# A change to a kernel

A Trainium2 kernel in Tile for eight cores. Each change is traced through the code before it is run; then its result is given, and at the end why.

## The inputs

From the reference program:

~~~python
kernel_name = 'mk_seq_preln_d1_jaxref_r8_52768e'
~~~

The reference program's inputs, by name, type and shape, before any split over the cores:

~~~text
L0_attn_x: bfloat16 [2, 1024, 128]
L0_attn_Wq: bfloat16 [128, 128]
L0_attn_bq: bfloat16 [128]
L0_attn_Wk: bfloat16 [128, 128]
L0_attn_bk: bfloat16 [128]
L0_attn_Wv: bfloat16 [128, 128]
L0_attn_bv: bfloat16 [128]
L0_attn_Wp: bfloat16 [128, 128]
L0_attn_bp: bfloat16 [128]
L0_attn_rel_bias_table: bfloat16 [32, 16]
L0_ffn_Wr: bfloat16 [128, 8]
L0_ffn_norm_w: bfloat16 [8, 128]
L0_ffn_Wg: bfloat16 [8, 128, 256]
L0_ffn_Wu: bfloat16 [8, 128, 256]
L0_ffn_Wd: bfloat16 [8, 256, 128]
L0_ffn_f_norm: bfloat16 [128]
L0_ffn_fWg: bfloat16 [128, 64]
L0_ffn_fWu: bfloat16 [128, 64]
L0_ffn_fWd: bfloat16 [64, 128]
~~~

## The kernel

This version passes the check below.

~~~python
import math
import ml_dtypes
import numpy as np
import concourse.bass as bass
from concourse import mybir
from concourse.kernels.custom_comms.mesh import tile_mesh_einops_device
F32 = mybir.dt.float32
FR = mybir.dt.float32r
BF = mybir.dt.bfloat16
AF = mybir.ActivationFunctionType
OP = mybir.AluOpType
GROUPS = [list(range(8))]
SCALE = 1.0 / math.sqrt(8.0)
NEAR = 240
def input_shard_spec():
    cols = ("core_b", "hbm")
    return {
        "L0_attn_x": ("core_a", None, None),
        "L0_attn_Wq": (None, cols),
        "L0_attn_Wk": (None, cols),
        "L0_attn_Wv": (None, cols),
        "L0_attn_bq": (cols,),
        "L0_attn_bk": (cols,),
        "L0_attn_rel_bias_table": (None, cols),
    }
def _bucket(n):
    n = np.maximum(n, 0)
    ns = np.maximum(n, 1).astype(np.float32)
    big = 16 + (np.log(ns / np.float32(16)) / np.float32(math.log(8.0)) * np.float32(16)).astype(np.int32)
    return np.where(n < 16, n, np.minimum(big, 31))
def _constants():
    bf = ml_dtypes.bfloat16
    inv = (1.0 / 10000.0 ** (np.arange(0, 8, 2, dtype=np.float32) / np.float32(8))).astype(np.float32)
    fr = np.arange(1024, dtype=np.float32)[:, None] * inv[None, :]
    fr = np.concatenate([fr, fr], -1)
    cos = np.cos(fr.astype(np.float64)).astype(np.float32)
    sin = np.sin(fr.astype(np.float64)).astype(np.float32)
    sin[:, :4] *= -1
    cs = np.concatenate([cos, sin], 1).reshape(8, 128, 16).transpose(1, 0, 2).copy()
    eye = np.eye(128, dtype=np.float32)
    p = np.arange(128)
    lstrict = (p[:, None] < p[None]).astype(np.float32)
    b = p // 64
    a_lt = (b[:, None] < b[None]).astype(np.float32)
    a_le = (b[:, None] <= b[None]).astype(np.float32)
    smask = np.tril(np.ones((8, 8), np.float32), -1)
    d = np.arange(128 + NEAR) - 127
    oh = np.zeros((33, d.size), np.float32)
    for k, dd in enumerate(d):
        if dd < 0:
            oh[32, k] = 1
        else:
            oh[int(_bucket(np.array(dd))), k] = 1
    f0 = np.concatenate([np.zeros((128, 64), np.float32), eye * (p < 64)], 1)
    f1 = np.concatenate([eye * (p >= 64), np.zeros((128, 64), np.float32)], 1)
    c2 = np.concatenate([eye[::-1], lstrict, a_lt, a_le, f0, f1], 1).astype(bf)
    return cs, eye, eye.astype(bf), c2, smask, oh.astype(bf)
def kernel(tc, ins, outs):
    with tc.manual_schedule():
        _body(tc, ins, outs)
def _body(tc, ins, outs):
    nc = tc.nc
    cs_np, eye_np, c1_np, c2_np, smask_np, oh_np = _constants()
    c_cs = nc.inline_tensor(cs_np, name="c_cs")
    c_eye = nc.inline_tensor(eye_np, name="c_eye")
    c_1 = nc.inline_tensor(c1_np, name="c_1")
    c_2 = nc.inline_tensor(c2_np, name="c_2")
    c_sm = nc.inline_tensor(smask_np, name="c_sm")
    c_oh = nc.inline_tensor(oh_np, name="c_oh")
    scr = nc.dram_tensor("toep", [4, 128 + NEAR], BF, kind="Internal")
    A = lambda n: ins["L0_attn_" + n]
    M = lambda n: ins["L0_ffn_" + n]
    x = A("x")
    out = outs[0]
    V, S, G, T = nc.vector, nc.scalar, nc.gpsimd, nc.tensor
    AX = mybir.AxisListType.X
    with (
        tc.sbuf_pool(name="const", bufs=1) as cp,
        tc.sbuf_pool(name="work", bufs=1) as wk,
        tc.sbuf_pool(name="pbuf", bufs=8) as pp,
        tc.sbuf_pool(name="act", bufs=3) as ap_,
        tc.psum_pool(name="psc", bufs=3) as psc,
        tc.psum_pool(name="ppv", bufs=1) as ppv,
        tc.psum_pool(name="pms", bufs=1) as pms,
    ):
        xn_ = [wk.tile([128, 4, 128], BF, name=f"x{v}") for v in range(2)]
        xsrc = lambda v: x[0, 512 * v:512 * v + 512, :].rearrange("(j p) c -> p j c", p=128)
        ident = cp.tile([128, 128], BF, name="ident")
        w = cp.tile([128, 96], BF, name="w")
        taug = cp.tile([33, 4], BF, name="taug")
        t31 = cp.tile([1, 4], BF, name="t31")
        oh = cp.tile([33, 128 + NEAR], BF, name="oh")
        bqk = cp.tile([128, 64], BF, name="bqk")
        cs = cp.tile([128, 8, 16], F32, name="cs")
        c2 = cp.tile([128, 768], BF, name="c2")
        rev_t = cp.tile([128, 128], BF, name="rev_t")
        rev = rev_t[:]
        lstr, a_lt, a_le = (c2[:, 128 * k:128 * k + 128] for k in range(3))
        sel = lambda v, b: c2[:, 384 + 192 * v + 64 * (1 - b):384 + 192 * v + 64 * (1 - b) + 128]
        nc.scalar.dma_start(out=ident[:], in_=c_1[:, :])
        nc.sync.dma_start(out=xn_[0][:], in_=xsrc(0))
        for k, n in enumerate(("Wq", "Wk", "Wv")):
            nc.sync.dma_start(out=w[:, 32 * k:32 * k + 32], in_=A(n)[:, :])
        nc.scalar.dma_start(out=oh[:], in_=c_oh[:, :])
        G.memset(taug[32:33, :], -30000.0)
        G.dma_start(out=taug[0:32, :], in_=A("rel_bias_table")[:, :])
        nc.sync.dma_start(out=cs[:], in_=c_cs[:, :, :])
        G.dma_start(out=t31[:], in_=A("rel_bias_table")[31:32, :])
        nc.sync.dma_start(out=bqk[:, 0:32], in_=A("bq")[:].unsqueeze(0).to_broadcast([128, 32]))
        nc.sync.dma_start(out=bqk[:, 32:64], in_=A("bk")[:].unsqueeze(0).to_broadcast([128, 32]))
        nc.sync.dma_start(out=xn_[1][:], in_=xsrc(1))
        nc.sync.dma_start(out=rev_t[:], in_=c_2[:, 0:128])
        avg = cp.tile([128, 128], BF, name="avg")
        V.memset(avg[:], 1.0 / 128)
        warm = cp.tile([1, 1], F32, name="warm")
        V.memset(warm[:], 0.0)
        S.activation(out=warm[:], in_=warm[:], func=AF.Exp)
        ones = cp.tile([1, 128], BF, name="ones")
        V.memset(ones[:], 1.0)
        mones = cp.tile([1, 128], BF, name="mones")
        V.memset(mones[:], -1.0)
        Qn = wk.tile([128, 8, 4, 32], BF, name="Qn")
        Kn = wk.tile([128, 8, 4, 32], BF, name="Kn")
        V.memset(Qn[:].rearrange("p j a c -> p (j a) c")[:, :, 24:32], 0.0)
        V.memset(Kn[:].rearrange("p j a c -> p (j a) c")[:, :, 24:32], 0.0)
        Vx = cp.tile([128, 8, 4, 36], FR, name="Vx")
        pwe = cp.tile([128, 8], F32, name="pwe")
        G.memset(pwe[:], -0.5)
        pwe3 = cp.tile([128, 3], F32, name="pwe3")
        G.memset(pwe3[:, 0:2], -0.5)
        G.memset(pwe3[:, 2:3], 0.5)
        ebase = cp.tile([128, 8], F32, name="ebase")
        G.memset(ebase[:], math.e)
        G.memset(Vx[:].bitcast(F32), 0.0)
        v0 = Vx[:].bitcast(F32)
        G.memset(bass.AP(tensor=v0.tensor, offset=v0.offset + 32, ap=[v0.ap[0], [144, 8], [37, 4]]), 1.0)
        vfr = Vx[:]
        wc = wk.tile([128, 96], F32, name="wc")
        whl = cp.tile([128, 2, 96], BF, name="whl")
        def centre():
            wm = pms.tile([128, 96], F32, name="wm", tag="ms")
            T.matmul(wm[:], lhsT=avg[:], rhs=w[:], start=True, stop=True)
            V.tensor_tensor(out=wc[:], in0=w[:], in1=wm[:], op=OP.subtract)
            V.tensor_copy(out=whl[:, 0, :], in_=wc[:])
            V.tensor_tensor(out=whl[:, 1, :], in0=wc[:], in1=whl[:, 0, :], op=OP.subtract)
        QT = cp.tile([128, 1024], BF, name="QT")
        KT = cp.tile([128, 1024], BF, name="KT")
        xT = wk.tile([128, 8, 128], BF, name="xT")
        L = [dict(), dict()]
        def ln_stats(v):
            d = L[v]
            st = wk.tile([128, 4, 6], F32, name=f"st{v}")
            for j in range(4):
                V.bn_stats(out=st[:, j, :], in_=xn_[v][:, j, :])
            dm = wk.tile([128, 4], F32, name=f"dm{v}")
            sv = wk.tile([128, 4], F32, name=f"sv{v}")
            rs = wk.tile([128, 4], F32, name=f"rs{v}")
            V.tensor_tensor(out=dm[:], in0=st[:, :, 1], in1=st[:, :, 4], op=OP.subtract)
            V.tensor_tensor(out=sv[:], in0=st[:, :, 2], in1=st[:, :, 5], op=OP.add)
            V.tensor_tensor(out=dm[:], in0=dm[:], in1=dm[:], op=OP.mult)
            V.tensor_scalar(out=sv[:], in0=sv[:], scalar1=1.0 / 128, scalar2=1e-5, op0=OP.mult, op1=OP.add)
            V.scalar_tensor_tensor(out=sv[:], in0=dm[:], scalar=0.25, in1=sv[:], op0=OP.mult, op1=OP.add)
            G.tensor_tensor(out=rs[:], in0=sv[:], in1=pwe[:, 0:4], op=OP.pow)
            d["rs"] = rs
        def ln_xT(v, eng):
            xps = psc.tile([128, 4, 128], BF, name=f"xps{v}", tag="sc")
            for j in range(4):
                T.transpose(out=xps[:, j, :], in_=xn_[v][:, j, :], identity=ident[:])
            if eng is S:
                S.copy(out=xT[:, 4 * v:4 * v + 4, :], in_=xps[:])
            else:
                V.tensor_copy(out=xT[:, 4 * v:4 * v + 4, :], in_=xps[:])
        def ln_proj(v):
            pj = (pms if v else psc).tile([128, 4, 128], F32, name=f"pj{v}", tag="ms" if v else "sc")
            pqk = pj[:].rearrange("p j c -> p (j c)")[:, 0:256].rearrange("p (j c) -> p j c", c=64)
            pv_ = pj[:].rearrange("p j c -> p (j c)")[:, 256:384].rearrange("p (j c) -> p j c", c=32)
            for j in range(4):
                for s_ in range(2):
                    T.matmul(pqk[:, j, :], lhsT=xT[:, 4 * v + j, :], rhs=whl[:, s_, 0:64], start=s_ == 0 and j == 0, stop=False)
                    T.matmul(pv_[:, j, :], lhsT=xT[:, 4 * v + j, :], rhs=whl[:, s_, 64:96], start=False, stop=s_ == 1 and j == 3)
            L[v]["pqk"], L[v]["pv"] = pqk, pv_
        def rope_bias(v, eng):
            J0 = 4 * v
            csv = cs[:, J0:J0 + 4, :]
            tb = lambda lo, hi: csv[:, :, lo:hi].unsqueeze(2).to_broadcast([128, 4, 8, hi - lo])
            bc = wk.tile([128, 4, 8, 8], F32, name=f"bc{v}")
            bt = wk.tile([128, 4, 8, 8], F32, name=f"bt{v}")
            bv_ = bqk[:].rearrange("p (h d) -> p h d", d=8).unsqueeze(1)
            eng.tensor_tensor(out=bc[:], in0=bv_.to_broadcast([128, 4, 8, 8]), in1=tb(0, 8), op=OP.mult)
            eng.tensor_tensor(out=bt[:, :, :, 0:4], in0=bv_[:, :, :, 4:8].to_broadcast([128, 4, 8, 4]), in1=tb(8, 12), op=OP.mult)
            eng.tensor_tensor(out=bt[:, :, :, 4:8], in0=bv_[:, :, :, 0:4].to_broadcast([128, 4, 8, 4]), in1=tb(12, 16), op=OP.mult)
            eng.tensor_tensor(out=bc[:], in0=bc[:], in1=bt[:], op=OP.add)
            L[v]["bc"] = bc
        def rope(v):
            d = L[v]
            pqk, rs = d["pqk"], d["rs"]
            csr = wk.tile([128, 4, 16], F32, name=f"csr{v}")
            V.tensor_tensor(out=csr[:], in0=cs[:, 4 * v:4 * v + 4, :], in1=rs[:].unsqueeze(2).to_broadcast([128, 4, 16]), op=OP.mult)
            tb = lambda lo, hi: csr[:, :, lo:hi].unsqueeze(2).to_broadcast([128, 4, 8, hi - lo])
            q4 = pqk.rearrange("p j (h d) -> p j h d", d=8)
            m1 = wk.tile([128, 4, 8, 8], F32, name=f"m1{v}")
            m2 = wk.tile([128, 4, 8, 8], F32, name=f"m2{v}")
            V.tensor_tensor(out=m1[:], in0=q4, in1=tb(0, 8), op=OP.mult)
            V.tensor_tensor(out=m2[:, :, :, 0:4], in0=q4[:, :, :, 4:8], in1=tb(8, 12), op=OP.mult)
            V.tensor_tensor(out=m2[:, :, :, 4:8], in0=q4[:, :, :, 0:4], in1=tb(12, 16), op=OP.mult)
            V.tensor_tensor(out=m1[:], in0=m1[:], in1=d["bc"][:], op=OP.add)
            rp = wk.tile([128, 2, 4, 32], F32, name=f"rp{v}")
            V.tensor_tensor(
                out=rp[:].rearrange("p q j c -> p j q c"),
                in0=m1[:].rearrange("p j (q a) d -> p j q (a d)", q=2),
                in1=m2[:].rearrange("p j (q a) d -> p j q (a d)", q=2), op=OP.add)
            d["rp"] = rp
        def hilo(v, eng):
            J0 = 4 * v
            rp = L[v]["rp"]
            q_r = rp[:, 0].rearrange("p j (a d) -> p (j a) d", d=8)
            k_r = rp[:, 1].rearrange("p j (a d) -> p (j a) d", d=8)
            qv = Qn[:, J0:J0 + 4].rearrange("p j a (s d) -> p (j a) s d", d=8)
            kv = Kn[:, J0:J0 + 4].rearrange("p j a (s d) -> p (j a) s d", d=8)
            cp_ = eng.copy if eng is S else eng.tensor_copy
            cp_(out=qv[:, :, 0:3:2, :], in_=q_r.unsqueeze(2).to_broadcast([128, 16, 2, 8]))
            cp_(out=kv[:, :, 0:2, :], in_=k_r.unsqueeze(2).to_broadcast([128, 16, 2, 8]))
            V.tensor_tensor(
                out=bass.AP(tensor=vfr.tensor, offset=vfr.offset + 144 * J0, ap=[vfr.ap[0], [144, 4], [44, 4], [1, 8]]),
                in0=L[v]["pv"].rearrange("p j (a d) -> p j a d", d=8),
                in1=L[v]["rs"][:].unsqueeze(2).unsqueeze(3).to_broadcast([128, 4, 4, 8]), op=OP.mult)
            V.tensor_tensor(out=qv[:, :, 1, :], in0=q_r, in1=qv[:, :, 0, :], op=OP.subtract)
            V.tensor_tensor(out=kv[:, :, 2, :], in0=k_r, in1=kv[:, :, 0, :], op=OP.subtract)
        def qkT(v, eng):
            J0 = 4 * v
            if v:
                both = pms.tile([128, 2, 4, 128], BF, name="qk_ps", tag="ms")
                qps, kps = both[:, 0], both[:, 1]
            else:
                qps = psc.tile([128, 4, 128], BF, name=f"qps{v}", tag="sc")[:]
                kps = psc.tile([128, 4, 128], BF, name=f"kps{v}", tag="sc")[:]
            for j in range(4):
                T.transpose(out=qps[:, j, :], in_=Qn[:, J0 + j].rearrange("p a c -> p (a c)"), identity=ident[:])
            V.tensor_copy(out=QT[:, 512 * v:512 * v + 512], in_=qps.rearrange("p j t -> p (j t)"))
            for j in range(4):
                T.transpose(out=kps[:, j, :], in_=Kn[:, J0 + j].rearrange("p a c -> p (a c)"), identity=ident[:])
            kdst = KT[:, 512 * v:512 * v + 512]
            if eng is S:
                S.copy(out=kdst, in_=kps.rearrange("p j t -> p (j t)"))
            else:
                V.tensor_copy(out=kdst, in_=kps.rearrange("p j t -> p (j t)"))
        hank = wk.tile([128, 4, NEAR], BF, name="hank")
        EB = cp.tile([128, 4, NEAR], F32, name="EB")
        def toeplitz():
            fps = pms.tile([4, 128 + NEAR], F32, name="fps", tag="ms")
            T.matmul(fps[:], lhsT=taug[:], rhs=oh[:], start=True, stop=True)
            fsb = wk.tile([4, 128 + NEAR], BF, name="fsb")
            S.copy(out=fsb[:], in_=fps[:])
            nc.sync.dma_start(out=scr[:, :], in_=fsb[:])
            sa = scr[:, :]
            nc.sync.dma_start(out=hank[:], in_=bass.AP(tensor=sa.tensor, offset=0, ap=[[1, 128], [128 + NEAR, 4], [1, NEAR]]))
        def near_factors(h):
            eps_ = ppv.tile([128, 2, NEAR], F32, name=f"eps{h}", tag="pv")
            T.matmul(eps_[:], lhsT=rev, rhs=hank[:, 2 * h:2 * h + 2, :], start=True, stop=False)
            T.matmul(eps_[:], lhsT=mones[:], rhs=t31[:, 2 * h:2 * h + 2].unsqueeze(2).to_broadcast([1, 2, NEAR]), start=False, stop=True)
            S.activation(out=EB[:, 2 * h:2 * h + 2, :], in_=eps_[:], func=AF.Exp, scale=SCALE)
        ln_stats(0)
        ln_xT(0, S)
        centre()
        toeplitz()
        rope_bias(0, V)
        ln_proj(0)
        ln_xT(1, S)
        ln_proj(1)
        rope(0)
        hilo(0, S)
        rope_bias(1, G)
        qkT(0, S)
        ln_stats(1)
        pid = nc.sync.partition_id()
        eye = cp.tile([128, 128], F32, name="eye")
        wp = cp.tile([128, 128], BF, name="wp")
        bvb = cp.tile([128, 1], BF, name="bvb")
        bpr = cp.tile([1, 128], BF, name="bpr")
        xs = wk.tile([128, 8, 32], BF, name="xs")
        nc.sync.dma_start(out=c2[:], in_=c_2[:, 128:896])
        nc.sync.dma_start(out=xs[:], in_=x[0, :, :].rearrange("(i p) c -> p i c", p=128)[:, :, bass.ds((pid % 4) * 32, 32)])
        nc.sync.dma_start(out=eye[:], in_=c_eye[:, :])
        nc.sync.dma_start(out=wp[:], in_=A("Wp")[:, :])
        nc.sync.dma_start(out=bvb[:], in_=A("bv")[:].unsqueeze(1))
        nc.sync.dma_start(out=bpr[:], in_=A("bp")[:].unsqueeze(0))
        wr_b = cp.tile([128, 8], BF, name="wr_b")
        nc.sync.dma_start(out=wr_b[:], in_=M("Wr")[:, :])
        nwt = cp.tile([128, 9], BF, name="nwt")
        nc.sync.dma_start(out=nwt[:, 0:8], in_=M("norm_w")[:, :].rearrange("e c -> c e"))
        nc.sync.dma_start(out=nwt[:, 8:9], in_=M("f_norm")[:].unsqueeze(1))
        wgu_r = wk.tile([128, 8, 2, 256], BF, name="wgu_r")
        fgu_r = wk.tile([128, 2, 64], BF, name="fgu_r")
        wd = cp.tile([128, 8, 2, 128], BF, name="wd")
        fwd = cp.tile([64, 128], BF, name="fwd")
        nc.sync.dma_start(out=wgu_r[:, :, 0, :], in_=M("Wg").rearrange("e c f -> c e f"))
        nc.sync.dma_start(out=wgu_r[:, :, 1, :], in_=M("Wu").rearrange("e c f -> c e f"))
        nc.sync.dma_start(out=fgu_r[:, 0, :], in_=M("fWg")[:, :])
        nc.sync.dma_start(out=fgu_r[:, 1, :], in_=M("fWu")[:, :])
        nc.sync.dma_start(out=wd[:], in_=M("Wd").rearrange("e (k p) h -> p e k h", p=128))
        nc.sync.dma_start(out=fwd[:], in_=M("fWd")[:, :])
        smask = cp.tile([128, 8], F32, name="smask")
        nc.sync.dma_start(out=smask[:], in_=c_sm[bass.ds(pid, 1), :].to_broadcast([128, 8]))
        wgu = cp.tile([128, 8, 2, 256], BF, name="wgu")
        fgu = cp.tile([128, 2, 64], BF, name="fgu")
        nwf = cp.tile([128, 9], F32, name="nwf")
        wr = cp.tile([128, 8], F32, name="wr")
        xrc = wk.tile([128, 2, 128], F32, name="xrc")
        xrx = wk.tile([128, 8, 32], BF, name="xrx")
        ohb = wk.tile([128, 2, 8], BF, name="ohb")
        bvm = wk.tile([128, 128], BF, name="bvm")
        def x_exchange():
            tile_mesh_einops_device(tc, xrx[:], xs[:], rearrange="R (t S) i c -> S (i t) R c", replica_groups=GROUPS)
        def small_consts():
            G.tensor_copy(out=bvm[:], in_=bvb[:].to_broadcast([128, 128]))
            G.tensor_copy(out=wr[:], in_=wr_b[:])
            G.tensor_copy(out=nwf[:], in_=nwt[:])
        def scale_w(e):
            V.tensor_scalar(out=wgu[:, e], in0=wgu_r[:, e], scalar1=nwf[:, e:e + 1], scalar2=None, op0=OP.mult)
            if e == 7:
                V.tensor_scalar(out=fgu[:], in0=fgu_r[:], scalar1=nwf[:, 8:9], scalar2=None, op0=OP.mult)
        def residual():
            rr = pms.tile([128, 2, 128], F32, name="rr", tag="ms")
            for v in range(2):
                T.matmul(rr[:, v, :], lhsT=bvm[:], rhs=wp[:], start=True, stop=False)
                T.matmul(rr[:, v, :], lhsT=ones[:], rhs=bpr[:], start=False, stop=False)
                for b in range(2):
                    T.matmul(rr[:, v, :], lhsT=sel(v, b), rhs=xrx[:, 4 * b:4 * b + 4, :].rearrange("p r c -> p (r c)"), start=False, stop=b == 1)
            V.tensor_copy(out=xrc[:], in_=rr[:])
        pairs = []
        for v in range(2):
            c0 = 512 * v
            tl = []
            for J in range(4 + 4 * v):
                qs = max(128 * J, c0)
                it = (J, qs, c0 + 512 - qs, 256 if J == 3 + 4 * v else 0)
                if it[3]:
                    tl[-1].append(it)
                else:
                    tl.append([it])
            if v:
                tl = tl[4:] + tl[3::-1]
            for ti, items in enumerate(tl):
                pairs.append(dict(v=v, items=items, first=ti == 0, last=ti == len(tl) - 1, tot=items[-1][3] + items[-1][2],
                                  c0=c0, nm=f"{v}_{items[0][0]}", s=[None, None], P=[None, None]))
        pvt = [None, None]
        def scores(m):
            if m >= len(pairs):
                return
            d = pairs[m]
            for pr in range(2):
                d["s"][pr] = psc.tile([128, 2, 512], F32, name=f"s{d['nm']}_{pr}", tag="sc")
            nI = len(d["items"])
            for k, (J, qs, wdt, off) in enumerate(d["items"]):
                for a in range(4):
                    T.matmul(d["s"][a // 2][:, a % 2, off:off + wdt], lhsT=KT[32 * a:32 * a + 32, 128 * J:128 * J + 128],
                             rhs=QT[32 * a:32 * a + 32, qs:qs + wdt], start=k == 0, stop=k == nI - 1, tile_position=(32 * a, 0))
        def expo(m, pr):
            d = pairs[m]
            P = pp.tile([128, 2, 512], FR, name=f"P{d['nm']}_{pr}", tag="P")
            d["P"][pr] = P
            S.activation(out=P[:, :, 0:d["tot"]], in_=d["s"][pr][:, :, 0:d["tot"]], func=AF.Exp, scale=SCALE)
        def near(m, pr, eng):
            d = pairs[m]
            for (J, qs, wdt, off) in d["items"]:
                u0 = qs - 128 * J
                nw = min(NEAR - u0, wdt)
                if nw > 0:
                    sl = d["P"][pr][:, :, off:off + nw]
                    eng.tensor_tensor(out=sl, in0=sl.bitcast(F32), in1=EB[:, 2 * pr:2 * pr + 2, u0:u0 + nw], op=OP.mult)
        def pvmm(m, prs=(0, 1)):
            if m < 0:
                return
            d = pairs[m]
            if d["first"] and 0 in prs:
                pvt[d["v"]] = ppv.tile([36, 512], F32, name=f"pv{d['v']}", tag="pv")
            pv = pvt[d["v"]]
            c0 = d["c0"]
            for pr in prs:
                for k, (J, qs, wdt, off) in enumerate(d["items"]):
                    for i in range(2):
                        T.matmul(pv[:, qs - c0:qs - c0 + wdt], lhsT=Vx[:, J, 2 * pr + i, :], rhs=d["P"][pr][:, i, off:off + wdt],
                                 start=d["first"] and pr == 0 and i == 0 and k == 0, stop=d["last"] and pr == 1 and i == 1 and k == len(d["items"]) - 1)
        yrt = [None, None]
        ysbt = [None, None]
        def y_evac(v):
            pv = pvt[v]
            ysb = wk.tile([36, 512], F32, name=f"ysb{v}")
            ysbt[v] = ysb
            V.tensor_copy(out=ysb[:, 0:256], in_=pv[:, 0:256])
            if v:
                S.copy(out=ysb[:, 256:512], in_=pv[:, 256:512])
            else:
                V.tensor_copy(out=ysb[:, 256:512], in_=pv[:, 256:512])
        def y_out(v):
            ysb = ysbt[v]
            yt = pms.tile([128, 4, 36], F32, name=f"yt{v}", tag="ms")
            for i in range(4):
                T.transpose(out=yt[:, i, :], in_=ysb[:, 128 * i:128 * i + 128], identity=eye[0:36, 0:36])
            rec = wk.tile([128, 4, 4], F32, name=f"rec{v}")
            V.reciprocal(out=rec[:], in_=yt[:, :, 32:36])
            yn = wk.tile([128, 4, 32], F32, name=f"yn{v}")
            V.tensor_tensor(
                out=yn[:].rearrange("p i (a d) -> p i a d", d=8), in0=yt[:, :, 0:32].rearrange("p i (a d) -> p i a d", d=8),
                in1=rec[:].unsqueeze(3).to_broadcast([128, 4, 4, 8]), op=OP.mult)
            yr = wk.tile([64, 8, 32], F32, name=f"yr{v}")
            tile_mesh_einops_device(tc, yr[:], yn[:], rearrange="R (t S) i c -> S (i t) R c", replica_groups=GROUPS)
            yrt[v] = yr
        R = [dict(), dict()]
        def route_units(v):
            d = R[v]
            def u0():
                yr = yrt[v]
                yp = pms.tile([128, 2, 64], F32, name=f"yp{v}", tag="ms")
                for b in range(2):
                    T.transpose(out=yp[:, b, :], in_=yr[:, 4 * b:4 * b + 4, :].rearrange("p r c -> p (r c)"), identity=eye[0:64, 0:64])
                d["yp"] = yp
            def u1():
                yh = wk.tile([128, 128], BF, name=f"yh{v}")
                yl = wk.tile([128, 128], BF, name=f"yl{v}")
                ypf = d["yp"][:].rearrange("p b t -> p (b t)")
                if v:
                    S.copy(out=yh[:], in_=ypf)
                else:
                    V.tensor_copy(out=yh[:], in_=ypf)
                V.tensor_tensor(out=yl[:], in0=ypf, in1=yh[:], op=OP.subtract)
                d["yh"], d["yl"] = yh, yl
            def u2():
                z = pms.tile([128, 128], F32, name=f"z{v}", tag="ms")
                T.matmul(z[:], lhsT=d["yh"][:], rhs=wp[:], start=True, stop=False)
                T.matmul(z[:], lhsT=d["yl"][:], rhs=wp[:], start=False, stop=True)
                d["z"] = z
            def u3():
                x2 = wk.tile([128, 128], F32, name=f"x2_{v}")
                V.tensor_tensor(out=x2[:], in0=d["z"][:], in1=xrc[:, v, :], op=OP.add)
                st = wk.tile([128, 6], F32, name=f"st2_{v}")
                mv = wk.tile([128, 2], F32, name=f"mv{v}")
                V.bn_stats(out=st[:], in_=x2[:])
                V.bn_aggr(out=mv[:], in_=st[:])
                va = wk.tile([128, 3], F32, name=f"va{v}")
                V.tensor_scalar(out=va[:, 0:3:2], in0=mv[:, 1:2].to_broadcast([128, 2]), scalar1=1.0 + 1e-6, scalar2=1e-11, op0=OP.mult, op1=OP.add)
                pw = wk.tile([128, 3], F32, name=f"pw{v}")
                G.tensor_tensor(out=pw[:, 0:1], in0=va[:, 0:1], in1=pwe3[:, 0:1], op=OP.pow)
                V.tensor_scalar(out=va[:, 1:2], in0=mv[:, 1:2], scalar1=1e-5, scalar2=None, op0=OP.add)
                G.tensor_tensor(out=pw[:, 1:3], in0=va[:, 1:3], in1=pwe3[:, 1:3], op=OP.pow)
                d.update(x2=x2, mv=mv, pw=pw)
            def u4():
                h = wk.tile([128, 128], F32, name=f"h{v}")
                V.tensor_scalar(out=h[:], in0=d["x2"][:], scalar1=d["mv"][:, 0:1], scalar2=d["pw"][:, 0:1], op0=OP.subtract, op1=OP.mult)
                hp = pms.tile([128, 128], F32, name=f"hp{v}", tag="ms")
                T.transpose(out=hp[:], in_=h[:], identity=eye[:])
                d["hp"] = hp
            def u5():
                hTf = wk.tile([128, 128], F32, name=f"hTf{v}")
                hTb = wk.tile([128, 128], BF, name=f"hTb{v}")
                V.tensor_copy(out=hTb[:], in_=d["hp"][:])
                if v:
                    S.copy(out=hTf[:], in_=d["hp"][:])
                else:
                    V.tensor_copy(out=hTf[:], in_=d["hp"][:])
                d["hTb"], d["hTf"] = hTb, hTf
            def u6():
                lp = pms.tile([128, 8], F32, name=f"lp{v}", tag="ms")
                T.matmul(lp[:], lhsT=d["hTf"][:], rhs=wr[:], start=True, stop=True)
                d["lp"] = lp
            def u7():
                pw = d["pw"]
                lg = wk.tile([128, 8], F32, name=f"lg{v}")
                V.tensor_scalar(out=lg[:], in0=d["lp"][:], scalar1=pw[:, 1:2], scalar2=pw[:, 2:3], op0=OP.mult, op1=OP.mult)
                m8 = wk.tile([128, 8], F32, name=f"m8{v}")
                V.max(out=m8[:], in_=lg[:])
                lm = wk.tile([128, 8], F32, name=f"lm{v}")
                V.tensor_scalar(out=lm[:], in0=lg[:], scalar1=m8[:, 0:1], scalar2=None, op0=OP.subtract)
                ex = wk.tile([128, 8], F32, name=f"ex{v}")
                G.tensor_tensor(out=ex[:], in0=ebase[:], in1=lm[:], op=OP.pow)
                ohf = wk.tile([128, 8], F32, name=f"ohf{v}")
                V.tensor_scalar(out=ohf[:], in0=lg[:], scalar1=m8[:, 1:2], scalar2=None, op0=OP.is_ge)
                V.tensor_copy(out=ohb[:, v, :], in_=ohf[:])
                d.update(ex=ex, ohf=ohf)
            def u8():
                xn = wk.tile([128, 128], F32, name=f"xn{v}")
                G.tensor_scalar(out=xn[:], in0=d["x2"][:], scalar1=d["mv"][:, 0:1], scalar2=d["pw"][:, 1:2], op0=OP.subtract, op1=OP.mult)
                base = wk.tile([128, 128], F32, name=f"base{v}")
                G.tensor_tensor(out=base[:], in0=d["x2"][:], in1=xn[:], op=OP.add)
                d.update(xn=xn, base=base)
            def u9():
                sm = wk.tile([128, 2], F32, name=f"sm{v}")
                V.reduce_sum(out=sm[:, 0:1], in_=d["ex"][:], axis=AX)
                V.reciprocal(out=sm[:, 1:2], in_=sm[:, 0:1])
                wt = wk.tile([128, 8], F32, name=f"wt{v}")
                V.scalar_tensor_tensor(out=wt[:], in0=d["ex"][:], scalar=sm[:, 1:2], in1=d["ohf"][:], op0=OP.mult, op1=OP.mult)
                sw = wk.tile([128, 1], F32, name=f"sw{v}")
                V.reduce_sum(out=sw[:], in_=wt[:], axis=AX)
                accp = wk.tile([128, 128], F32, name=f"accp{v}")
                G.tensor_scalar(out=accp[:], in0=d["xn"][:], scalar1=sw[:], scalar2=None, op0=OP.mult)
                acc = wk.tile([128, 128], F32, name=f"acc{v}")
                d.update(wt=wt, acc=acc, accp=accp)
            return [u0, u1, u2, u3, u4, u5, u6, u7, u8, u9]
        def e_up(v, g):
            d = R[v]
            gu = psc.tile([128, 2, 512], F32, name=f"gu{v}_{g}", tag="sc")
            d["gu", g] = gu
            if g == 4:
                for k in range(2):
                    T.matmul(gu[0:64, 0, 128 * k:128 * k + 128], lhsT=fgu[:, k, :], rhs=d["hTb"][:], start=True, stop=True)
                return
            for k in range(2):
                for q in range(4):
                    e, f = 2 * g + q // 2, q % 2
                    T.matmul(gu[:, k, 128 * q:128 * q + 128], lhsT=wgu[:, e, k, 128 * f:128 * f + 128], rhs=d["hTb"][:], start=True, stop=True)
        def e_act(v, g):
            d = R[v]
            gu = d["gu", g]
            pr, wd_ = (64, 128) if g == 4 else (128, 512)
            ga = ap_.tile([pr, wd_], BF, name=f"ga{v}_{g}", tag="ga")
            S.activation(out=ga[:], in_=gu[0:pr, 0, 0:wd_], func=AF.Gelu)
            d["ga", g] = ga
        def e_mul(v, g):
            d = R[v]
            gu = d["gu", g]
            pr, wd_ = (64, 128) if g == 4 else (128, 512)
            at = ap_.tile([pr, wd_], BF, name=f"at{v}_{g}", tag="at")
            src = gu[0:64, 0, 128:256] if g == 4 else gu[:, 1, :]
            V.tensor_tensor(out=at[:], in0=d["ga", g][:], in1=src, op=OP.mult)
            d["at", g] = at
        def e_dn(v, g):
            d = R[v]
            at = d["at", g]
            if g == 4:
                T.matmul(d["gu", 4][:, 1, 0:128], lhsT=at[:], rhs=fwd[:], start=True, stop=True)
                return
            D = d["gu", g][:, 0, 0:256].rearrange("p (i c) -> p i c", i=2)
            d["D", g] = D
            for i in range(2):
                for f in range(2):
                    T.matmul(D[:, i, :], lhsT=at[:, 256 * i + 128 * f:256 * i + 128 * f + 128], rhs=wd[:, 2 * g + i, f, :], start=f == 0, stop=f == 1)
        def e_acc(v, g):
            d = R[v]
            if g == 4:
                fo = wk.tile([128, 128], F32, name=f"fo{v}")
                S.copy(out=fo[:], in_=d["gu", 4][:, 1, 0:128])
                d["fo"] = fo
                return
            acc, wt = d["acc"], d["wt"]
            if g == 3:
                V.tensor_tensor(out=acc[:], in0=acc[:], in1=d["accp"][:], op=OP.add)
            for i in range(2):
                e = 2 * g + i
                D = d["D", g][:, i, :]
                if i == 1 and g < 3:
                    t = ap_.tile([128, 128], F32, name=f"t{v}_{g}", tag="t")
                    S.activation(out=t[:], in_=D, func=AF.Copy, scale=wt[:, e:e + 1])
                    G.tensor_tensor(out=d["accp"][:], in0=d["accp"][:], in1=t[:], op=OP.add)
                elif e == 0:
                    V.tensor_scalar(out=acc[:], in0=D, scalar1=wt[:, e:e + 1], scalar2=None, op0=OP.mult)
                else:
                    V.scalar_tensor_tensor(out=acc[:], in0=D, scalar=wt[:, e:e + 1], in1=acc[:], op0=OP.mult, op1=OP.add)
        gat = wk.tile([128, 8, 16], BF, name="gat")
        def count_gather():
            tile_mesh_einops_device(tc, gat[:], ohb[:].rearrange("p v e -> p (v e)"), repeat="R p c -> S p R c", replica_groups=GROUPS)
        def positions():
            gs = wk.tile([128, 16], BF, name="gs")
            gl = wk.tile([128, 16], BF, name="gl")
            gmk = wk.tile([128, 8, 16], F32, name="gmk")
            with nc.allow_low_precision(reason="counts up to 8 are exact in bf16"):
                V.reduce_sum(out=gs[:], in_=gat[:].rearrange("p r c -> p c r"), axis=AX)
                V.tensor_tensor(out=gmk[:], in0=gat[:], in1=smask[:].unsqueeze(2).to_broadcast([128, 8, 16]), op=OP.mult)
                V.reduce_sum(out=gl[:], in_=gmk[:].rearrange("p r c -> p c r"), axis=AX)
            pos = pms.tile([128, 2, 8], F32, name="pos", tag="ms")
            for v in range(2):
                T.matmul(pos[:, v, :], lhsT=(lstr, a_le)[v], rhs=gs[:, 0:8], start=True, stop=False)
                T.matmul(pos[:, v, :], lhsT=(a_lt, lstr)[v], rhs=gs[:, 8:16], start=False, stop=False)
                T.matmul(pos[:, v, :], lhsT=ident[:], rhs=gl[:, 8 * v:8 * v + 8], start=False, stop=True)
            ov = wk.tile([128, 2, 2], F32, name="ov")
            dr = wk.tile([128, 2, 8], F32, name="dr")
            for v in range(2):
                V.scalar_tensor_tensor(out=dr[:, v, :], in0=pos[:, v, :], scalar=512.0, in1=R[v]["ohf"][:], op0=OP.is_ge, op1=OP.mult)
            V.reduce_max(out=ov[:, 0, :], in_=dr[:], axis=AX)
            V.tensor_scalar(out=ov[:, 1, :], in0=ov[:, 0, :], scalar1=-1.0, scalar2=1.0, op0=OP.mult, op1=OP.add)
            for v in range(2):
                R[v]["ov"], R[v]["nov"] = ov[:, 0, v:v + 1], ov[:, 1, v:v + 1]
        def fin_base(v):
            d = R[v]
            fb = wk.tile([128, 128], F32, name=f"fb{v}")
            V.scalar_tensor_tensor(out=fb[:], in0=d["fo"][:], scalar=d["ov"], in1=d["base"][:], op0=OP.mult, op1=OP.add)
            d["fb"] = fb
        def final(v):
            d = R[v]
            res = wk.tile([128, 128], BF, name=f"res{v}")
            V.scalar_tensor_tensor(out=res[:], in0=d["acc"][:], scalar=d["nov"], in1=d["fb"][:], op0=OP.mult, op1=OP.add)
            ev = wk.tile([128, 8, 128], BF, name=f"ev{v}")
            tile_mesh_einops_device(tc, ev[:], res[:], repeat="R p c -> S p R c", replica_groups=GROUPS)
            for b in range(2):
                (nc.sync, nc.scalar)[b].dma_start(out=out[b, 512 * v:512 * v + 512, :].rearrange("(k r) c -> k r c", r=8), in_=ev[64 * b:64 * b + 64])
        r0, r1 = route_units(0), route_units(1)
        fill = {
            (0, 1): [lambda: near_factors(0), lambda: near_factors(1), lambda: rope(1), lambda: hilo(1, G)],
            (1, 0): [lambda: qkT(1, V)],
            (1, 1): [lambda: near(0, 0, V), lambda: near(0, 1, G)],
            (2, 0): [small_consts, x_exchange],
            (2, 1): [lambda: near(1, 0, V), lambda: near(1, 1, G)],
            (3, 0): [lambda: near(2, 0, V), lambda: near(2, 1, G)],
            (3, 1): [lambda: scale_w(0), lambda: scale_w(1)],
            (4, 0): [lambda: near(3, 0, V), lambda: near(3, 1, G)],
            (4, 1): [lambda: y_evac(0), lambda: near(4, 0, V), lambda: near(4, 1, G)],
            (5, 1): [lambda: y_out(0), lambda: near(5, 0, V), lambda: near(5, 1, G)],
            (6, 0): [lambda: scale_w(2), lambda: scale_w(3)],
            (6, 1): [residual, lambda: near(6, 0, V), lambda: near(6, 1, G)],
            (7, 0): [lambda: scale_w(4), lambda: scale_w(5)],
            (7, 1): [r0[0], r0[1], lambda: scale_w(6), lambda: scale_w(7)],
            (8, 1): [r0[2], r0[3]],
            (9, 1): [r0[4], r0[5]],
        }
        pv_after = {2: [0], 3: [1], 4: [2], 5: [3], 6: [4], 7: [5], 8: [6, 7], 9: [8]}
        NP = len(pairs)
        scores(0)
        for m in range(NP):
            expo(m, 0)
            for f in fill.get((m, 0), []):
                f()
            expo(m, 1)
            scores(m + 1)
            for k in pv_after.get(m, []):
                pvmm(k)
            for f in fill.get((m, 1), []):
                f()
        pvmm(NP - 1)
        y_evac(1)
        y_out(1)
        r0[6]()
        r0[7]()
        r0[8]()
        r0[9]()
        wrm2 = cp.tile([1, 1], F32, name="wrm2")
        S.activation(out=wrm2[:], in_=warm[:], func=AF.Gelu)
        e_up(0, 0)
        e_up(0, 1)
        e_up(0, 4)
        e_act(0, 0)
        e_act(0, 1)
        e_act(0, 4)
        e_mul(0, 0)
        e_dn(0, 0)
        e_mul(0, 1)
        r1[0]()
        r1[1]()
        e_dn(0, 1)
        r1[2]()
        e_acc(0, 0)
        e_mul(0, 4)
        e_up(0, 2)
        e_act(0, 2)
        r1[3]()
        e_dn(0, 4)
        e_acc(0, 4)
        e_acc(0, 1)
        r1[4]()
        r1[5]()
        e_up(1, 0)
        r1[6]()
        e_mul(0, 2)
        e_act(1, 0)
        r1[7]()
        count_gather()
        e_dn(0, 2)
        e_up(0, 3)
        e_act(0, 3)
        e_mul(1, 0)
        e_acc(0, 2)
        e_mul(0, 3)
        e_dn(1, 0)
        e_dn(0, 3)
        e_up(1, 1)
        e_act(1, 1)
        r1[8]()
        r1[9]()
        e_acc(0, 3)
        e_acc(1, 0)
        e_mul(1, 1)
        e_up(1, 4)
        e_act(1, 4)
        positions()
        fin_base(0)
        final(0)
        e_dn(1, 1)
        e_up(1, 2)
        e_act(1, 2)
        e_mul(1, 4)
        e_dn(1, 4)
        e_acc(1, 1)
        e_mul(1, 2)
        e_up(1, 3)
        e_act(1, 3)
        e_acc(1, 4)
        fin_base(1)
        e_dn(1, 2)
        e_mul(1, 3)
        e_acc(1, 2)
        e_dn(1, 3)
        e_acc(1, 3)
        final(1)
~~~

## The check

Each version is built for the chip and then run in the instruction-level simulator with its race detector on. The run must end, and the outputs must be finite and agree with the reference within bounds. A version can fail by a data race, a semaphore race, a deadlock, NaN or inf, wrong values, a read of memory that it has not written, or a refusal by the build. The simulator fills memory that was never written with NaN and refuses most reads of bytes that still belong to an earlier tile. Tile gives a tile its slot at its first write; tiles of one tag take their slots in the order in which the code first writes them, while other ready work may be reordered; a deadlock over slots is found when the kernel is built.

## Change 1, to the kernel above

~~~diff
--- before.py
+++ after.py
@@ -152,6 +152,10 @@
             st = wk.tile([128, 4, 6], F32, name=f"st{v}")
             for j in range(4):
                 V.bn_stats(out=st[:, j, :], in_=xn_[v][:, j, :])
+            d["st"] = st
+        def ln_rstd(v):
+            d = L[v]
+            st = d["st"]
             dm = wk.tile([128, 4], F32, name=f"dm{v}")
             sv = wk.tile([128, 4], F32, name=f"sv{v}")
             rs = wk.tile([128, 4], F32, name=f"rs{v}")
@@ -203,27 +207,34 @@
             V.tensor_tensor(out=m1[:], in0=q4, in1=tb(0, 8), op=OP.mult)
             V.tensor_tensor(out=m2[:, :, :, 0:4], in0=q4[:, :, :, 4:8], in1=tb(8, 12), op=OP.mult)
             V.tensor_tensor(out=m2[:, :, :, 4:8], in0=q4[:, :, :, 0:4], in1=tb(12, 16), op=OP.mult)
-            V.tensor_tensor(out=m1[:], in0=m1[:], in1=d["bc"][:], op=OP.add)
+            V.tensor_tensor(out=m1[:], in0=m1[:], in1=m2[:], op=OP.add)
+            d["m1"] = m1
+        def rope_end(v):
+            d = L[v]
+            m1 = d["m1"]
             rp = wk.tile([128, 2, 4, 32], F32, name=f"rp{v}")
             V.tensor_tensor(
                 out=rp[:].rearrange("p q j c -> p j q c"),
                 in0=m1[:].rearrange("p j (q a) d -> p j q (a d)", q=2),
-                in1=m2[:].rearrange("p j (q a) d -> p j q (a d)", q=2), op=OP.add)
+                in1=d["bc"][:].rearrange("p j (q a) d -> p j q (a d)", q=2), op=OP.add)
             d["rp"] = rp
-        def hilo(v, eng):
+        def v_evac(v):
+            V.tensor_tensor(
+                out=bass.AP(tensor=vfr.tensor, offset=vfr.offset + 576 * v, ap=[vfr.ap[0], [144, 4], [44, 4], [1, 8]]),
+                in0=L[v]["pv"].rearrange("p j (a d) -> p j a d", d=8),
+                in1=L[v]["rs"][:].unsqueeze(2).unsqueeze(3).to_broadcast([128, 4, 4, 8]), op=OP.mult)
+        def hilo(v, qc, kc, mid=None):
             J0 = 4 * v
             rp = L[v]["rp"]
             q_r = rp[:, 0].rearrange("p j (a d) -> p (j a) d", d=8)
             k_r = rp[:, 1].rearrange("p j (a d) -> p (j a) d", d=8)
             qv = Qn[:, J0:J0 + 4].rearrange("p j a (s d) -> p (j a) s d", d=8)
             kv = Kn[:, J0:J0 + 4].rearrange("p j a (s d) -> p (j a) s d", d=8)
-            cp_ = eng.copy if eng is S else eng.tensor_copy
-            cp_(out=qv[:, :, 0:3:2, :], in_=q_r.unsqueeze(2).to_broadcast([128, 16, 2, 8]))
-            cp_(out=kv[:, :, 0:2, :], in_=k_r.unsqueeze(2).to_broadcast([128, 16, 2, 8]))
-            V.tensor_tensor(
-                out=bass.AP(tensor=vfr.tensor, offset=vfr.offset + 144 * J0, ap=[vfr.ap[0], [144, 4], [44, 4], [1, 8]]),
-                in0=L[v]["pv"].rearrange("p j (a d) -> p j a d", d=8),
-                in1=L[v]["rs"][:].unsqueeze(2).unsqueeze(3).to_broadcast([128, 4, 4, 8]), op=OP.mult)
+            qc(out=qv[:, :, 0:3:2, :], in_=q_r.unsqueeze(2).to_broadcast([128, 16, 2, 8]))
+            kc(out=kv[:, :, 0:2, :], in_=k_r.unsqueeze(2).to_broadcast([128, 16, 2, 8]))
+            v_evac(v)
+            if mid:
+                mid()
             V.tensor_tensor(out=qv[:, :, 1, :], in0=q_r, in1=qv[:, :, 0, :], op=OP.subtract)
             V.tensor_tensor(out=kv[:, :, 2, :], in0=k_r, in1=kv[:, :, 0, :], op=OP.subtract)
         def qkT(v, eng):
@@ -254,24 +265,28 @@
             nc.sync.dma_start(out=scr[:, :], in_=fsb[:])
             sa = scr[:, :]
             nc.sync.dma_start(out=hank[:], in_=bass.AP(tensor=sa.tensor, offset=0, ap=[[1, 128], [128 + NEAR, 4], [1, NEAR]]))
-        def near_factors(h):
-            eps_ = ppv.tile([128, 2, NEAR], F32, name=f"eps{h}", tag="pv")
-            T.matmul(eps_[:], lhsT=rev, rhs=hank[:, 2 * h:2 * h + 2, :], start=True, stop=False)
-            T.matmul(eps_[:], lhsT=mones[:], rhs=t31[:, 2 * h:2 * h + 2].unsqueeze(2).to_broadcast([1, 2, NEAR]), start=False, stop=True)
-            S.activation(out=EB[:, 2 * h:2 * h + 2, :], in_=eps_[:], func=AF.Exp, scale=SCALE)
+        def near_factors():
+            eps_ = psc.tile([128, 2, 512], F32, name="eps_", tag="sc")
+            for h in range(2):
+                o = eps_[:, h, 0:2 * NEAR].rearrange("p (a u) -> p a u", a=2)
+                T.matmul(o, lhsT=rev, rhs=hank[:, 2 * h:2 * h + 2, :], start=True, stop=False)
+                T.matmul(o, lhsT=mones[:], rhs=t31[:, 2 * h:2 * h + 2].unsqueeze(2).to_broadcast([1, 2, NEAR]), start=False, stop=True)
+            S.activation(out=EB[:].rearrange("p (h a) u -> p h (a u)", h=2), in_=eps_[:, :, 0:2 * NEAR], func=AF.Exp, scale=SCALE)
         ln_stats(0)
+        ln_rstd(0)
         ln_xT(0, S)
         centre()
         toeplitz()
-        rope_bias(0, V)
+        rope_bias(0, G)
         ln_proj(0)
         ln_xT(1, S)
         ln_proj(1)
         rope(0)
-        hilo(0, S)
-        rope_bias(1, G)
+        ln_stats(1)
+        rope_end(0)
+        hilo(0, S.copy, S.copy, mid=lambda: ln_rstd(1))
+        rope_bias(1, V)
         qkT(0, S)
-        ln_stats(1)
         pid = nc.sync.partition_id()
         eye = cp.tile([128, 128], F32, name="eye")
         wp = cp.tile([128, 128], BF, name="wp")
@@ -498,12 +513,14 @@
             return [u0, u1, u2, u3, u4, u5, u6, u7, u8, u9]
         def e_up(v, g):
             d = R[v]
-            gu = psc.tile([128, 2, 512], F32, name=f"gu{v}_{g}", tag="sc")
-            d["gu", g] = gu
             if g == 4:
+                gu = ppv.tile([128, 2, 256], F32, name=f"gu{v}_{g}", tag="pv")
+                d["gu", g] = gu
                 for k in range(2):
                     T.matmul(gu[0:64, 0, 128 * k:128 * k + 128], lhsT=fgu[:, k, :], rhs=d["hTb"][:], start=True, stop=True)
                 return
+            gu = psc.tile([128, 2, 512], F32, name=f"gu{v}_{g}", tag="sc")
+            d["gu", g] = gu
             for k in range(2):
                 for q in range(4):
                     e, f = 2 * g + q // 2, q % 2
@@ -564,7 +581,7 @@
             gmk = wk.tile([128, 8, 16], F32, name="gmk")
             with nc.allow_low_precision(reason="counts up to 8 are exact in bf16"):
                 V.reduce_sum(out=gs[:], in_=gat[:].rearrange("p r c -> p c r"), axis=AX)
-                V.tensor_tensor(out=gmk[:], in0=gat[:], in1=smask[:].unsqueeze(2).to_broadcast([128, 8, 16]), op=OP.mult)
+                G.tensor_tensor(out=gmk[:], in0=gat[:], in1=smask[:].unsqueeze(2).to_broadcast([128, 8, 16]), op=OP.mult)
                 V.reduce_sum(out=gl[:], in_=gmk[:].rearrange("p r c -> p c r"), axis=AX)
             pos = pms.tile([128, 2, 8], F32, name="pos", tag="ms")
             for v in range(2):
@@ -582,7 +599,8 @@
         def fin_base(v):
             d = R[v]
             fb = wk.tile([128, 128], F32, name=f"fb{v}")
-            V.scalar_tensor_tensor(out=fb[:], in0=d["fo"][:], scalar=d["ov"], in1=d["base"][:], op0=OP.mult, op1=OP.add)
+            G.tensor_scalar(out=fb[:], in0=d["fo"][:], scalar1=d["ov"], scalar2=None, op0=OP.mult)
+            G.tensor_tensor(out=fb[:], in0=fb[:], in1=d["base"][:], op=OP.add)
             d["fb"] = fb
         def final(v):
             d = R[v]
@@ -591,25 +609,29 @@
             ev = wk.tile([128, 8, 128], BF, name=f"ev{v}")
             tile_mesh_einops_device(tc, ev[:], res[:], repeat="R p c -> S p R c", replica_groups=GROUPS)
             for b in range(2):
-                (nc.sync, nc.scalar)[b].dma_start(out=out[b, 512 * v:512 * v + 512, :].rearrange("(k r) c -> k r c", r=8), in_=ev[64 * b:64 * b + 64])
+                nc.sync.dma_start(out=out[b, 512 * v:512 * v + 512, :].rearrange("(k r) c -> k r c", r=8), in_=ev[64 * b:64 * b + 64])
         r0, r1 = route_units(0), route_units(1)
         fill = {
-            (0, 1): [lambda: near_factors(0), lambda: near_factors(1), lambda: rope(1), lambda: hilo(1, G)],
-            (1, 0): [lambda: qkT(1, V)],
-            (1, 1): [lambda: near(0, 0, V), lambda: near(0, 1, G)],
+            (0, 1): [near_factors, lambda: rope(1), lambda: rope_end(1), lambda: hilo(1, V.tensor_copy, G.tensor_copy)],
+            (0, 2): [lambda: qkT(1, V)],
+            (1, 2): [lambda: near(0, 0, V), lambda: near(0, 1, G)],
             (2, 0): [small_consts, x_exchange],
-            (2, 1): [lambda: near(1, 0, V), lambda: near(1, 1, G)],
+            (2, 2): [lambda: near(1, 0, V), lambda: near(1, 1, G)],
             (3, 0): [lambda: near(2, 0, V), lambda: near(2, 1, G)],
-            (3, 1): [lambda: scale_w(0), lambda: scale_w(1)],
+            (3, 2): [lambda: scale_w(0), lambda: scale_w(1)],
             (4, 0): [lambda: near(3, 0, V), lambda: near(3, 1, G)],
-            (4, 1): [lambda: y_evac(0), lambda: near(4, 0, V), lambda: near(4, 1, G)],
-            (5, 1): [lambda: y_out(0), lambda: near(5, 0, V), lambda: near(5, 1, G)],
+            (4, 1): [residual],
+            (4, 2): [lambda: y_evac(0), lambda: near(4, 0, V), lambda: near(4, 1, G)],
+            (5, 1): [lambda: y_out(0)],
+            (5, 2): [lambda: near(5, 0, V), lambda: near(5, 1, G)],
             (6, 0): [lambda: scale_w(2), lambda: scale_w(3)],
-            (6, 1): [residual, lambda: near(6, 0, V), lambda: near(6, 1, G)],
-            (7, 0): [lambda: scale_w(4), lambda: scale_w(5)],
-            (7, 1): [r0[0], r0[1], lambda: scale_w(6), lambda: scale_w(7)],
-            (8, 1): [r0[2], r0[3]],
-            (9, 1): [r0[4], r0[5]],
+            (6, 2): [lambda: near(6, 0, V), lambda: near(6, 1, G), lambda: scale_w(4), lambda: scale_w(5)],
+            (7, 1): [r0[0], r0[1]],
+            (7, 2): [r0[2], r0[3], lambda: scale_w(6)],
+            (8, 1): [r0[4], r0[5]],
+            (8, 2): [lambda: scale_w(7)],
+            (9, 1): [r0[6], r0[7]],
+            (9, 2): [lambda: e_up(0, 0)],
         }
         pv_after = {2: [0], 3: [1], 4: [2], 5: [3], 6: [4], 7: [5], 8: [6, 7], 9: [8]}
         NP = len(pairs)
@@ -619,82 +641,85 @@
             for f in fill.get((m, 0), []):
                 f()
             expo(m, 1)
+            if m == 0:
+                for f in fill[0, 1]:
+                    f()
             scores(m + 1)
+            if m:
+                for f in fill.get((m, 1), []):
+                    f()
             for k in pv_after.get(m, []):
                 pvmm(k)
-            for f in fill.get((m, 1), []):
+            for f in fill.get((m, 2), []):
                 f()
         pvmm(NP - 1)
         y_evac(1)
         y_out(1)
-        r0[6]()
-        r0[7]()
-        r0[8]()
-        r0[9]()
         wrm2 = cp.tile([1, 1], F32, name="wrm2")
         S.activation(out=wrm2[:], in_=warm[:], func=AF.Gelu)
-        e_up(0, 0)
         e_up(0, 1)
-        e_up(0, 4)
         e_act(0, 0)
         e_act(0, 1)
+        r0[8]()
+        e_mul(0, 0)
+        e_up(0, 4)
         e_act(0, 4)
-        e_mul(0, 0)
         e_dn(0, 0)
+        r0[9]()
         e_mul(0, 1)
         r1[0]()
         r1[1]()
-        e_dn(0, 1)
         r1[2]()
-        e_acc(0, 0)
-        e_mul(0, 4)
         e_up(0, 2)
         e_act(0, 2)
+        e_acc(0, 0)
         r1[3]()
+        e_dn(0, 1)
+        e_mul(0, 4)
         e_dn(0, 4)
-        e_acc(0, 4)
-        e_acc(0, 1)
         r1[4]()
         r1[5]()
         e_up(1, 0)
         r1[6]()
+        e_act(1, 0)
+        e_acc(0, 1)
         e_mul(0, 2)
-        e_act(1, 0)
         r1[7]()
         count_gather()
+        e_acc(0, 4)
         e_dn(0, 2)
         e_up(0, 3)
         e_act(0, 3)
         e_mul(1, 0)
+        e_dn(1, 0)
         e_acc(0, 2)
-        e_mul(0, 3)
-        e_dn(1, 0)
-        e_dn(0, 3)
         e_up(1, 1)
         e_act(1, 1)
+        e_mul(0, 3)
+        e_dn(0, 3)
         r1[8]()
         r1[9]()
+        e_acc(1, 0)
+        e_up(1, 2)
+        e_act(1, 2)
+        e_mul(1, 1)
+        e_dn(1, 1)
         e_acc(0, 3)
-        e_acc(1, 0)
-        e_mul(1, 1)
         e_up(1, 4)
         e_act(1, 4)
         positions()
+        e_up(1, 3)
+        e_act(1, 3)
+        e_mul(1, 2)
+        e_mul(1, 4)
+        e_dn(1, 2)
+        e_dn(1, 4)
+        e_acc(1, 1)
+        e_acc(1, 4)
         fin_base(0)
         final(0)
-        e_dn(1, 1)
-        e_up(1, 2)
-        e_act(1, 2)
-        e_mul(1, 4)
-        e_dn(1, 4)
-        e_acc(1, 1)
-        e_mul(1, 2)
-        e_up(1, 3)
-        e_act(1, 3)
-        e_acc(1, 4)
+        e_mul(1, 3)
         fin_base(1)
-        e_dn(1, 2)
-        e_mul(1, 3)
         e_acc(1, 2)
         e_dn(1, 3)
         e_acc(1, 3)
~~~

### Trace

1. The diff in order.
- `ln_stats` is split; `ln_rstd` takes `st` from `d["st"]`.
- `rope` now adds `m2` into `m1`. `rope_end` adds `bc` into `rp`.
- `v_evac` is taken out of `hilo`, which gains copy functions and `mid`.
- `near_factors` becomes one call with a two-bank tile of tag "sc".
- The prologue is reordered: `rope_bias(0, G)`, `rope_bias(1, V)`, `ln_stats(1)` earlier.
- `e_up` for g == 4 takes `[128, 2, 256]` of tag "pv".
- `gmk` and `fin_base` move to G. Both output DMAs go to `nc.sync`.
- `fill` gets a slot 2, the main loop changes, and the tail is reordered.

2. `ln_rstd`: who sets `st`, and when? `ln_stats(0)` then `ln_rstd(0)` run back to back. `ln_stats(1)` runs before `hilo(0, ..., mid=lambda: ln_rstd(1))`. `rs` for v=1 is first read in `rope(1)`, a fill of (0, 1), so it is set by then.

3. Rope arithmetic. The old sum was (m1 + bc) + m2; the new one is (m1 + m2) + bc. `m1` and `m2` carry `rs` through `csr`, while `bc` does not, as before. `bc` is `[128, 4, 8, 8]`, and the rearrange "p j (q a) d -> p j q (a d)" fits it as it fitted `m2`. Only rounding differs. `rope_bias(0, G)` precedes `rope_end(0)`, and `rope_bias(1, V)` precedes `rope_end(1)`. Its operands `bqk` (bf16) and `cs` (fp32) are in SBUF, so G may read them.

4. `v_evac`: the offset 576*v equals 144*4*v, the old value. Its `in0` is PSUM and `in1` SBUF, on V. In `hilo(1, V.tensor_copy, G.tensor_copy)`, G reads `rp` and writes `Kn`, both SBUF. The V subtract of `kv[:, :, 0, :]` follows that G copy in the code, so Tile tracks the dependency.

5. `near_factors`: `o = eps_[:, h, 0:2 * NEAR]` is 480 fp32 out of 512, so each h stays in its own bank. Each h opens with start=True and closes with stop=True, and the two zero regions are different banks. The activation reads `eps_[:, :, 0:480]`, all written. `EB` `[128, 4, 240]` becomes `[128, 2, 480]` with (a u) contiguous, so shapes agree.

   Does it find a slot of three? `eps_` takes the third. `scores(1)` then needs the two slots freed by `expo(0, 0)` and `expo(0, 1)`, both earlier in the code. No cycle forms there.

6. Pairs and the loop. For v=0 the lists are [0], [1], [2,3]; for v=1 they are [4], [5], [6,7], [3], [2], [1], [0], ten pairs in all. At m=0 fill (0, 1) runs once, because the second call is under `if m:`. `qkT(1, V)` in (0, 2) comes before `scores(3)` at m=2, the first read of the second half of `QT`. Its `qk_ps` takes the "ms" slot after `rope(1)` and `v_evac(1)` read `pj1`.

7. Does each `near` precede its `pvmm`? near 0 at (1, 2), pv at m=2. near 1 at (2, 2), pv at m=3. near 2 at (3, 0), pv at m=4. near 3 at (4, 0), pv at m=5. near 4 at (4, 2), pv at m=6. near 5 at (5, 2), pv at m=7. near 6 at (6, 2), pv at m=8. Pair 7 has J=2, u0 = 512 - 256 = 256 > 240, so none is needed. With eight "P" buffers, `expo(5)` needs pair 1 released, and `pvmm(1)` ran at m=3.

8. Could `residual` at (4, 1) read unfilled `xrx`? `small_consts` and `x_exchange` are at (2, 0), and `c2` is loaded in the prologue. `rr` holds "ms" only until the V copy, ahead of `yt0` at (5, 1). The body of the mesh call is not printed. The six calls keep their order: x, y0, y1, count, final 0, final 1.

9. Tag "pv", one bank: `pv0` is emptied by `y_evac(0)` at (4, 2) and `pv1` is first written by `pvmm(3)` at m=5. `gu0_4` follows `y_evac(1)`. `[128, 2, 256]` fp32 is 2 KiB, one bank, so the pools remain 6 + 1 + 1 = 8 banks.

   Now gate, up and down results of g=4 share one bank. `e_up` writes columns 0:128 and 128:256 as single matmuls, so a start that clears bits loses no partial sum; the Trainium skill says only bits are cleared, not data. `e_dn` writes `[:, 1, 0:128]` (columns 256 to 383) after `at`, which needs V's read, which needs S's read through `ga`. So PE meets no reader in that bank. `gu1_4` needs `e_acc(0, 4)`, listed after `count_gather()`, while `e_up(1, 4)` is later.

10. Tag "sc" in the tail, held sets. `gu0_0` is at (9, 2), when pair 8's slots are free. Then 0_1, then 0_2 fills the third once pair 9 has been read. `e_acc(0, 0)` precedes 1_0. `e_acc(0, 1)` precedes 0_3. `e_acc(0, 2)` precedes 1_1. `e_acc(1, 0)` precedes 1_2. `e_acc(0, 3)` precedes 1_3. Every release is above the write that needs it, so no wait runs backward.

11. Pool `act`, three each. "ga" order: 00, 01, 04, 02, 10, 03, 11, 12, 14, 13. Is the third before it multiplied in time? mul00 before act02, mul01 before act10, mul04 before act03, mul02 before act11, mul10 before act12, mul03 before act14, mul11 before act13. "at" has the same order, and dn00, dn01, dn04, dn02, dn10, dn03, dn11 each precede the multiply that reuses the slot.

12. Python names and values: `r0[8]` sets `xn`, then `r0[9]` sets `acc`, `accp`, `wt`, before `e_acc(0, 0)`. `r1[8]`, `r1[9]` precede `e_acc(1, 0)`. Accumulation order stays 0, 1, 2, 3 in both halves. `e_up(0, 0)` needs `hTb` from `r0[5]` at (8, 1). `wgu` experts 2g, 2g+1 are all scaled by (8, 2), `fgu` too. `r1[5]` precedes `e_up(1, 0)`. `ohb` has both halves from `r0[7]` and `r1[7]` before `count_gather()`.

13. "ms" in the tail: lp0 is read in `r0[7]`, then yt1, yp1, z1, hp1, lp1, pos, each read before the next write.

14. G operands: `gat`, `smask`, `gmk`, `fo`, `ov`, `base`, `fb` are SBUF. The skill bars GpSimd from PSUM, and `fo` was copied out by S in `e_acc(v, 4)`. `fin_base(0)` follows `positions()` and `e_acc(0, 4)`; `fin_base(1)` follows `e_acc(1, 4)`. The two G steps on `fb` work the same partitions, and the arithmetic is fo*ov + base as before. `gmk` is fp32, with bf16 kept for the V reduction inside the low-precision block.

15. Output DMAs on `nc.sync`: four copies to disjoint regions of `out`, each after its `ev`. `final(0)` waits in that queue for peers that issue the same `res0` send earlier than anything of `final(1)`, so no cross-core loop appears in the printed lines.

16. Weighing: no step left a fault. The riskiest new access is the g=4 down product written into the bank that also holds the gate and up products; the chain `ga`, `at`, then `lhsT=at[:]` closes it. The slots of "sc" close by step 10. What is unseen is the mesh call's interior. The forecast is a pass.

Verdict before the run: it passes the check (chance of passing: 88 in 100).

### Result

The version passed the check.

## Why change 1 passed

A near version deadlocked:

~~~text
concourse.bass_interp.DeadlockException: Deadlock detected!
Tile gu1_0_756 (needed by I-757, InstMatmult from kernel.py::525) is waiting for a slot of tag 'sc' of pool 'psc' (bufs=3); all of that tag's slots are held by gu0_1_664, gu0_2_737, gu0_4_673.
If the tiles on a line above must be live at the same time, raise bufs= for their tag or give some of them another tag.
Core 0, ins I-758, InstMatmult from kernel.py::525 deadlocked waiting for instruction I-757, InstMatmult from kernel.py::525 to start in instruction I-758
Core 0, ins I-759, InstMatmult from kernel.py::525 deadlocked waiting for instruction I-758, InstMatmult from kernel.py::525 to start in instruction I-759
[cut]
~~~

From that version to this one (the hunks that bear on the fault; one other is left out):

~~~diff
--- before.py
+++ after.py
@@ -514,10 +514,12 @@
         def e_up(v, g):
             d = R[v]
-            gu = psc.tile([128, 2, 512], F32, name=f"gu{v}_{g}", tag="sc")
-            d["gu", g] = gu
             if g == 4:
+                gu = ppv.tile([128, 2, 256], F32, name=f"gu{v}_{g}", tag="pv")
+                d["gu", g] = gu
                 for k in range(2):
                     T.matmul(gu[0:64, 0, 128 * k:128 * k + 128], lhsT=fgu[:, k, :], rhs=d["hTb"][:], start=True, stop=True)
                 return
+            gu = psc.tile([128, 2, 512], F32, name=f"gu{v}_{g}", tag="sc")
+            d["gu", g] = gu
             for k in range(2):
                 for q in range(4):
@@ -657,16 +659,18 @@
         S.activation(out=wrm2[:], in_=warm[:], func=AF.Gelu)
         e_up(0, 1)
-        e_up(0, 4)
         e_act(0, 0)
         e_act(0, 1)
+        r0[8]()
+        e_mul(0, 0)
+        e_up(0, 4)
         e_act(0, 4)
-        r0[8]()
+        e_dn(0, 0)
         r0[9]()
-        e_mul(0, 0)
-        e_dn(0, 0)
         e_mul(0, 1)
         r1[0]()
         r1[1]()
         r1[2]()
+        e_up(0, 2)
+        e_act(0, 2)
         e_acc(0, 0)
         r1[3]()
@@ -674,11 +678,9 @@
         e_mul(0, 4)
         e_dn(0, 4)
-        e_up(0, 2)
-        e_act(0, 2)
         r1[4]()
         r1[5]()
         e_up(1, 0)
+        r1[6]()
         e_act(1, 0)
-        r1[6]()
         e_acc(0, 1)
         e_mul(0, 2)
~~~

The tightest place is the tail's "sc" tag, three slots for the expert groups of both token halves. In this version `e_up` with `g == 4` takes `ppv.tile([128, 2, 256], F32, ...)` of tag "pv", so only eight `gu` tiles use "sc", in the order 0_0, 0_1, 0_2, 1_0, 0_3, 1_1, 1_2, 1_3. Each tile from 1_0 on reuses a slot whose last reader stands earlier: `e_acc(0, 0)` before `e_up(1, 0)`, then `e_acc(0, 1)`, `e_acc(0, 2)`, `e_acc(1, 0)`, `e_acc(0, 3)`.

The near version put `gu0_4` in "sc" too. There `gu0_2` had taken the slot that `gu0_0` left, and `gu1_0` found `gu0_1`, `gu0_2` and `gu0_4` holding all three, as the message says.

The release of `gu0_1` was `e_acc(0, 1)`, listed after `e_up(1, 0)` and `e_act(1, 0)`. Its `S.activation` on `D` stands behind `e_act(1, 0)` on ScalarE, in the written order that `tc.manual_schedule()` keeps, and that activation waits for `gu1_0`. That cycle is likely: the printed message shows the slot and I-758, I-759 behind I-757, while its remaining lines are cut.

On a chip. No chip run of this version is shown, and a pass in the simulator leaves that open.

The trace in hindsight. The forecast was right. Step 10 decided it: its five releases recount correctly, and step 9 gives the "pv" bank that makes them possible. The eight-bank total (6 + 1 + 1), the "ga" and "at" orders of step 11 and the pair list of step 6 recount as stated. 

Step 16 ranked the shared g=4 bank as riskiest; the near run points instead to the slots, which step 10 had closed. Steps 8 and 15 rested on the unprinted mesh call; the pass settles that for the simulator only.

To carry over. When a tail is reordered around a small set of PSUM slots, list the tag's tiles in first-write order and check that each reused slot's last reader stands before the new write and not behind a dependent of that write on its own engine.
